# A change to a kernel

A Trainium2 kernel in raw Bass. Each change is traced through the code before it is run; then its result is given, and at the end why.

## The inputs

The reference program's inputs, by name, type and shape:

~~~text
L0_attn_x: float32 [4, 2048, 512]
L0_attn_W_kv_down: float32 [512, 128]
L0_attn_W_k_up: float32 [128, 512]
L0_attn_W_v_up: float32 [128, 512]
L0_attn_W_q: float32 [512, 512]
L0_attn_W_q_rope: float32 [512, 32]
L0_attn_W_k_rope: float32 [128, 32]
L0_attn_W_o: float32 [512, 512]
L0_ffn_W_r: float32 [512, 512]
L0_ffn_W_k: float32 [512, 512]
L0_ffn_W_v: float32 [512, 512]
L0_ffn_mu_r: float32 [512]
L0_ffn_mu_k: float32 [512]
L0_c: float32 [4, 512]
L0_wmod: float32 [512, 3072]
~~~

## The kernel

This version passes the check below. Parts that the changes do not touch are left out, as marked.

~~~python
from contextlib import ExitStack
import concourse.bass as bass
from concourse import mybir
F32 = mybir.dt.float32
F32R = mybir.dt.float32r
BF16 = mybir.dt.bfloat16
ALU = mybir.AluOpType
ACT = mybir.ActivationFunctionType
AX_X = mybir.AxisListType.X
P = 128
NB, T, D = 4, 2048, 512
NH, HD, DR = 16, 32, 32
DC = 128
CH = 512
NCH = NB * T // CH
TCH = T // CH
NC = D // P
TB = CH // P
GH = P // HD
NG = NH // GH
NU = NG * NB
SCALE = (HD + DR) ** -0.5
EPS = 1e-5
MASKED = -1e30
def as_f32(ap):
    return ap.bitcast(F32)
def waits(eng, *pairs):
    pairs = [(sem, v if isinstance(v, int) else eng.snap(v)) for sem, v in pairs]
    for sem, v in pairs:
# ... lines 30 to 32 left out
    eng.sem_inc(mark, 1)
def three_pass(mm, out, stat, mov, first=True, last=True):
# ... lines 35 to 41 stand in the diff
        c_t = sb("c_t", [P, NC, NB], F32)
# ... lines 43 to 61 stand in the diff
        @block.scalar
# ... lines 63 to 68 stand in the diff
            pool.memset(keep["ident_b"][:], 0.0).then_inc(fill, 1)
            pool.memset(keep["mask_kq"][:], 0.0).then_inc(fill, 1)
            pool.memset(keep["mask_qk"][:], 0.0).then_inc(fill, 1)
            pool.wait_ge(fill, 4)
            for name in ("ident_f", "ident_b"):
                pool.affine_select(out=keep[name][:], in_=keep[name][:], compare_op=ALU.not_equal, fill=1.0,
                                   base=0, pattern=[[-1, P]], channel_multiplier=1).then_inc(filled, 1)
            pool.affine_select(out=keep["mask_kq"][:], in_=keep["mask_kq"][:], compare_op=ALU.is_ge, fill=MASKED,
                               base=0, pattern=[[1, P]], channel_multiplier=-1).then_inc(filled, 1)
            pool.affine_select(out=keep["mask_qk"][:], in_=keep["mask_qk"][:], compare_op=ALU.is_ge, fill=MASKED,
                               base=0, pattern=[[-1, P]], channel_multiplier=1).then_inc(filled, 1)
        @block.vector
        def _(dve):
            links = [0]
            def link(ins):
                links[0] += 1
                ins.then_inc(v_chain, 1)
                dve.wait_ge(v_chain, links[0])
            dve.memset(keep["minus_half"][:], -0.5)
            dve.memset(keep["ones32"][:], 1.0)
            link(dve.memset(keep["carry_flag"][:], 1.0))
            for n in range(0, NCH, TCH):
                dve.memset(keep["carry_flag"][:, n:n + 1], 0.0)
            dve.wait_ge(e_done, 1)
# ... lines 93 to 106 stand in the diff
            dve.scalar_tensor_tensor(out=gate[:], in0=gabs[:], scalar=0.25, in1=graw[:],
                                     op0=ALU.max, op1=ALU.mult).then_inc(gate_ready, 1)
        @block.tensor
# ... lines 110 to 138 stand in the diff
        rstd = sb("rstd", [P, TB], F32)
        xn = sb("xn", [P, TB, D], F32)
        h_f = sb("h_f", [P, NC, CH], F32)
        h = pair("h", [P, NC, CH])
# ... lines 143 to 156 stand in the diff
        grp_ready, hi_ready = sem("grp_ready"), sem("hi_ready")
        rot_mul, rot_sum, rot_hi, rot_lo = sem("rot_mul"), sem("rot_sum"), sem("rot_hi"), sem("rot_lo")
        taken = [sem(f"taken{s}") for s in range(4)]
        st_q, st_k, st_v, st_r = sem("st_q"), sem("st_k"), sem("st_v"), sem("st_r")
        GRP = ["qr", "c", "q0", "q1", "q2", "q3", "kr", "k0", "k1", "k2", "k3", "v0", "v1", "v2", "v3"]
        NGRP = len(GRP)
        IDX = {g: i for i, g in enumerate(GRP)}
        USES = [len(range(s, NGRP, 4)) for s in range(4)]
        HI = {g: i + 1 for i, g in enumerate(["c", "q0", "q1", "q2", "q3", "k0", "k1", "k2", "k3"])}
# ... lines 166 to 168 left out
        def bank_free(g, n):
            i = IDX[g]
# ... lines 171 to 195 stand in the diff
            to_v = scratch["v"].rearrange("(g n) p m c -> n p g m c", g=NG)
            to_r = [[scratch[a].rearrange("(g n) p t -> n p g t", g=NG) for a in pr]
                    for pr in (("qr_hi", "kr_hi"), ("qr_lo", "kr_lo"))]
            def body(n, load_x, load_tab):
                if load_x:
                    wait_alone(sp, xn_ready, TB * (n + 1) + TB, sp_mark)
                    sp.dma_start(x_sb[:], x_v[n + 2]).then_inc(x_in, 16)
                wait_alone(sp, hi_ready, len(HI) * n + HI["q3"], sp_mark)
                sp.dma_start(to["q_hi"][n], as_f32(q[0][:])).then_inc(st_q, 16)
# ... lines 205 to 208 left out
                sp.dma_start(to["q_lo"][n], as_f32(q[1][:])).then_inc(st_q, 16)
                wait_alone(sp, rot_hi, 2 * n + 2, sp_mark)
                if load_tab:
                    sp.dma_start(rot_tab[:], dram["rope"][n + 1]).then_inc(tab_in, 16)
                for j in range(2):
                    sp.dma_start(to_r[0][j][n], as_f32(rot[0][:, j, None, :]).broadcast_to([DR, NG, CH])).then_inc(st_r, 16)
                wait_alone(sp, rot_lo, 2 * n + 2, sp_mark)
                for j in range(2):
                    sp.dma_start(to_r[1][j][n], as_f32(rot[1][:, j, None, :]).broadcast_to([DR, NG, CH])).then_inc(st_r, 16)
                wait_alone(sp, hi_ready, len(HI) * n + HI["k3"], sp_mark)
                sp.dma_start(to["k_hi"][n], as_f32(k[0][:])).then_inc(st_k, 16)
                for g in ("k3", "k2", "k1", "k0"):
                    wait_alone(sp, *was_taken(g, n), sp_mark)
                sp.dma_start(to["k_lo"][n], as_f32(k[1][:])).then_inc(st_k, 16)
# ... lines 223 to 230 left out
                sp.wait_ge(s, per * NCH + 1)
        @block.vector
# ... lines 233 to 242 stand in the diff
                    dve.bn_stats(stats[:, m, :], x_sb[:, m, :]).then_inc(bn_done, 1)
                wait_alone(dve, bn_done, TB * n + TB, dve_mark)
# ... lines 245 to 247 left out
                dve.tensor_scalar(veps[:], mv[:, :, 1], EPS, None, ALU.add).then_inc(veps_done, 1)
            def normalise(n, reuse):
# ... lines 250 to 252 left out
                for m in range(TB):
                    dve.tensor_scalar(xn[:, m, :], x_sb[:, m, :], mv[:, m, 0:1], rstd[:, m:m + 1],
                                      ALU.subtract, ALU.mult).then_inc(xn_ready, 1)
            def modulate(n, reuse):
                for c in range(NC):
# ... lines 258 to 260 left out
                    dve.tensor_scalar(h_f[:, c, :], ps_t[:, c, :], keep["mod"][:, 1, c, bass.ds(n, 1)],
                                      keep["mod"][:, 0, c, bass.ds(n, 1)], ALU.mult, ALU.add).then_inc(hf_ready, 1)
            def rotate(g, j, n, reuse):
                if j == 0:
                    dve.wait_ge(tab_in, 16 * n + 16)
# ... lines 266 to 274 left out
            def low_part(g, dst, hi, n, store, per):
# ... lines 276 to 279 left out
                dve.tensor_tensor(dst, ps[:, b, :], as_f32(hi), ALU.subtract).then_inc(taken[b], 1)
# ... lines 281 to 302 left out
            body(NCH - 1, False, True)
        @block.scalar
# ... lines 305 to 313 stand in the diff
                for c in range(NC):
                    act.wait_ge(hf_ready, NC * n + c + 1)
                    act.copy(h[0][:, c, :], h_f[:, c, :]).then_inc(hhi_ready, 1)
            def high_part(g, dst, n, store, per):
# ... lines 318 to 320 left out
                act.copy(dst, ps[:, IDX[g] % 4, :]).then_inc(hi_ready, 1)
            def rotary_high(j, n):
                act.wait_ge(rot_sum, 2 * n + j + 1)
                act.wait_ge(st_r, 64 * n + 1)
                act.copy(rot[0][:, j, :], rot_f[:, j, :]).then_inc(rot_hi, 1)
# ... lines 326 to 345 left out
        def _(pool):
# ... lines 347 to 368 left out
        def _(pe):
            mm = pe.matmul
            def transposes(n, reuse):
# ... lines 372 to 374 left out
                for c in range(NC):
                    for m in range(TB):
                        last = pe.transpose(ps_t[:, c, m * P:(m + 1) * P], xn[:, m, c * P:(c + 1) * P], keep["ident_f"][:])
                    last.then_inc(t_ready, 1)
            def over_channels(g, w, lo_col, width, n):
                pe.wait_ge(*bank_free(g, n))
                for c in range(NC):
                    last = three_pass(mm, ps[0:width, IDX[g] % 4, :],
                                      [a[:, c, lo_col:lo_col + width] for a in w], [a[:, c, :] for a in h],
                                      first=(c == 0), last=(c == NC - 1))
                last.then_inc(grp_ready, 1)
            def from_latent(g, stat, mov, width, n):
                pe.wait_ge(*bank_free(g, n))
                three_pass(mm, ps[0:width, IDX[g] % 4, :], stat, mov).then_inc(grp_ready, 1)
            def body(n, nxt):
                pe.wait_ge(hlo_ready, NC * n + NC)
                over_channels("qr", w_qr, 0, 2 * DR, n)
                over_channels("c", w_down, 0, DC, n)
                for g in range(3):
                    over_channels(f"q{g}", w_q, g * P, P, n)
                if nxt:
                    transposes(n + 1, True)
                over_channels("q3", w_q, 3 * P, P, n)
                pe.wait_ge(*was_taken("c", n))
                from_latent("kr", [a[:] for a in w_kr], [a[:] for a in ckv], 2 * DR, n)
                for g in range(NG):
# ... lines 401 to 407 stand in the diff
            body(NCH - 1, False)
STEPS = [TB * (j + 1) for j in range(TCH)]
FIRST = [sum(STEPS[:j]) for j in range(TCH)]
NSTEP = sum(STEPS)
RING = 4
SBANKS = 3
MBANKS = 3
SHARE_OF = ("TTTT", "GGGTGGGG", "GGGTGGGTGGGG", "GGGTGGGTGGGTGGGG")
# ... lines 416 to 429 left out
def max_schedule():
# ... lines 431 to 441 left out
    for j in range(TCH):
        last = max(s for s in plan if pieces[j][-1] in plan[s])
        plan[last + 1].append((j, "turn"))
    return plan
def attention(nc, keep, scratch):
    with ExitStack() as ctx:
        sb = lambda n, s, d: ctx.enter_context(nc.sbuf_tensor("att_" + n, s, d))
        sem = lambda n: ctx.enter_context(nc.semaphore("att_" + n))
        k_a = sb("k_a", [P, GH, T], F32R)
        k_b = sb("k_b", [2 * HD + 1, GH, T], F32R)
# ... lines 452 to 462 left out
        ps_o = ctx.enter_context(nc.psum_tensor("att_ps_o", [P, CH], F32))
        ps_d = ctx.enter_context(nc.psum_tensor("att_ps_d", [P, CH], F32))
        ps_m = ctx.enter_context(nc.psum_tensor("att_ps_m", [P, MBANKS, CH], F32))
# ... lines 466 to 481 left out
        ones_ready = sem("ones_ready")
# ... lines 483 to 510 left out
        def _(sp):
# ... lines 512 to 576 left out
        def _(act):
# ... lines 578 to 592 left out
            def take_output(u, j):
                act.wait_ge(pv_done, NSTEP * u + FIRST[j] + STEPS[j] + RING)
                act.wait_ge(o_ready, TCH * u + j + 1)
                act.copy(o_raw[:], ps_o[:]).then_inc(o_copied, 1)
# ... lines 597 to 605 left out
        @block.vector
        def _(dve):
# ... lines 608 to 614 stand in the diff
                    dve.wait_ge(piece_ready, seq + 1)
                    if item[1] == "turn":
# ... lines 617 to 619 left out
                    _, hh, r, kc = item
# ... lines 621 to 633 left out
            def body(u, nxt):
# ... lines 635 to 640 left out
                for s in range(NSTEP + 1):
                    items, extra = kept_items(s, nxt), extras[s]
                    for n in range(len(extra) + 1):
                        part = items[len(items) * n // (len(extra) + 1):len(items) * (n + 1) // (len(extra) + 1)]
                        if s == NSTEP:
                            part = items if n == 0 else []
                        maxima(u, part, place)
                        place += len(part)
# ... lines 649 to 653 left out
            body(NU - 1, False)
        @block.gpsimd
# ... lines 656 to 661 stand in the diff
                    c0 = CH - step_width(s)
                    new = probs[s % RING][:, :, c0:CH]
                    pool.wait_ge(probs_ready, heads_ready(u, s, GH - 1))
                    if len(steps) == 2:
                        pool.wait_ge(den_ready, len(CLOSED) * u + CLOSED.index(j) + 1)
                        pool.tensor_tensor(sum_g[:], probs[(FIRST[j] + steps[0]) % RING][:], new, ALU.add).then_inc(sum_added, 1)
                    else:
                        pool.wait_ge(sum_added, summed(u, j, steps[0]) - 1)
                        pool.tensor_tensor(sum_g[:, :, c0:CH], sum_g[:, :, c0:CH], new, ALU.add).then_inc(sum_added, 1)
            with pool.Fori(0, NU) as u:
                body(u)
        @block.tensor
# ... lines 674 to 680 stand in the diff
                j, bank = item[0], place % MBANKS
                if place >= MBANKS:
# ... lines 683 to 686 left out
                if item[1] == "turn":
                    pe.wait_ge(max_ready, TCH * u + j + 1)
                    pe.transpose(ps_m[0:GH * TB, bank, 0:P], row_max[:, j, :], keep["ident_f"][:]).then_inc(piece_ready, 1)
                    return
                _, hh, r, kc = item
# ... lines 692 to 700 left out
                last = mm(ps_m[:, bank, 0:width], q_a[j][:, hh, r * P:(r + 1) * P], keys, start=True, stop=(kc < j))
                if kc == j:
                    last = mm(ps_m[:, bank, width - P:width], keep["ident_b"][:], keep["mask_qk"][:], start=False, stop=True)
                last.then_inc(piece_ready, 1)
            def scores(u, j, i, hh):
# ... lines 706 to 718 left out
                last = mm(out[:, c0:CH], k_b[:, hh, i * P:(i + 1) * P], q_b[j][:, hh, c0:CH], start=False, stop=not diagonal)
                if diagonal:
                    last = mm(out[:, c0:c0 + P], keep["ident_b"][:], keep["mask_kq"][:], start=False, stop=True)
                last.then_inc(scores_ready, 1)
            def over_keys(out, stat, mov, start, stop, c0=0):
                for hh in range(GH):
                    last = mm(out[hh * HD:(hh + 1) * HD, c0:CH], stat(hh), mov[:, hh, c0:CH],
# ... lines 726 to 728 left out
            def weighted_values(u, j, i):
# ... lines 730 to 736 left out
                last = over_keys(ps_o, lambda hh: v[:, i // TB, i % TB, hh * HD:(hh + 1) * HD], probs[s % RING],
                                 start=(i == 0), stop=(i == STEPS[j] - 1), c0=c0)
                if SHARE_OF[j][i] == "T":
                    first = i == SHARE_OF[j].index("T")
                    if first:
                        pe.wait_ge(rden_ready, TB * (TCH * u + j + 1))
                    last = over_keys(ps_d, ones, probs[s % RING], start=first,
                                     stop=(j not in CLOSED and i == STEPS[j] - 1), c0=c0)
                last.then_inc(pv_done, 1)
            def close_denominators(u, j):
# ... lines 747 to 749 left out
                last = over_keys(ps_d, ones, sum_g, start=("T" not in SHARE_OF[j]), stop=True)
                last.then_inc(den_ready, 1)
            def body(u, nxt):
                place = NAHEAD
                before = None
                for s in range(NSTEP + 1):
# ... lines 756 to 760 left out
                    for n, part in enumerate(parts):
                        part()
# ... lines 763 to 765 left out
                    if DEN_AT.get(s) in CLOSED:
                        close_denominators(u, DEN_AT[s])
# ... lines 768 to 773 stand in the diff
def feedforward(nc, keep, dram, scratch, out):
    with ExitStack() as ctx:
        sb = lambda n, s, d: ctx.enter_context(nc.sbuf_tensor("ffn_" + n, s, d))
        sem = lambda n: ctx.enter_context(nc.semaphore("ffn_" + n))
        pair = lambda n, s: (sb(n + "_hi", s, F32R), sb(n + "_lo", s, F32R))
        w_o, w_r, w_k, w_v = (pair(n, [P, NC, D]) for n in ("w_o", "w_r", "w_k", "w_v"))
        mu = sb("mu", [P, 2, NC], F32)
        gate = sb("gate", [P, NB, 2, D], F32)
        att_f = sb("att_f", [P, NG, CH], F32)
        att = pair("att", [P, NG, CH])
        x_sb = sb("x_sb", [P, TB, D], F32)
        x1 = sb("x1", [P, TB, D], F32)
        x1_kept = sb("x1_kept", [P, TB, D], F32)
# ... lines 787 to 791 left out
        diff = sb("diff", [P, NC, CH], F32)
        mix_f = sb("mix_f", [P, 2, 2, CH], F32)
        mix_r, mix_k = pair("mix_r", [P, NC, CH]), pair("mix_k", [P, NC, CH])
        gate_r = sb("gate_r", [P, TB, D], F32)
        relu = sb("relu", [P, 2, CH], F32)
        act_f = sb("act_f", [P, 2, CH], F32)
# ... lines 798 to 806 stand in the diff
        taken = [sem(f"taken{s}") for s in range(4)]
        x1_ready, x1_copied = sem("x1_ready"), sem("x1_copied")
# ... lines 809 to 811 left out
        mix_ready, mix_hi, mix_lo = ([sem(f"{a}_{g}") for g in "rk"] for a in ("mix_ready", "mix_hi", "mix_lo"))
# ... lines 813 to 815 left out
        IDX = {g: i for i, g in enumerate(GRP)}
# ... lines 817 to 827 left out
            return (taken[m], 1) if isinstance(n, int) and n == 0 else was_taken(f"o{m}", n - 1)
        sp_mark, dve_mark, pool_mark = sem("sp_mark"), sem("dve_mark"), sem("pool_mark")
# ... lines 830 to 850 stand in the diff
            sp.dma_start(x_sb[:], x_v[1]).then_inc(x_in, 16)
            def body(n, ahead):
                if ahead:
                    wait_alone(sp, att_lo, NG * (n + 2), sp_mark)
                    sp.dma_start(att_f[:], att_v[n + 2]).then_inc(att_in, 16)
                    wait_alone(sp, x1_ready, TB * (n + 2), sp_mark)
                    sp.dma_start(x_sb[:], x_v[n + 2]).then_inc(x_in, 16)
                wait_alone(sp, y_ready, TB * n + TB + 1, sp_mark)
                sp.dma_start(y_v[n], x1_kept[:]).then_inc(y_stored, 16)
# ... lines 860 to 864 left out
        @block.vector
        def _(dve):
# ... lines 867 to 879 stand in the diff
                for m in range(TB):
                    dve.wait_ge(*o_ready(m, n))
                    dve.tensor_tensor(x1[:, m, :], ps[:, m, :], gate[:, bass.ds(b, 1), 0, :].rearrange("p o d -> p (o d)"),
                                      ALU.mult).then_inc(taken[m], 1)
            def layernorm(n):
                for m in range(TB):
                    dve.wait_ge(x1_ready, TB * n + m + 1)
                    dve.bn_stats(stats[:, m, :], x1[:, m, :]).then_inc(bn_done, 1)
# ... lines 888 to 891 left out
                dve.tensor_scalar(veps[:], mv[:, :, 1], EPS, None, ALU.add).then_inc(veps_done, 1)
            def normalise(n):
                dve.wait_ge(rstd_done, n + 1)
                for m in range(TB):
                    dve.tensor_scalar(xn[:, m, :], x1[:, m, :], mv[:, m, 0:1], rstd[:, m:m + 1],
                                      ALU.subtract, ALU.mult).then_inc(xn_ready, 1)
# ... lines 898 to 906 left out
                dve.tensor_scalar(h2[:, c, 1:1 + CH], ps_t[:, c, :], keep["mod"][:, 3, c, bass.ds(n, 1)],
                                  keep["mod"][:, 2, c, bass.ds(n, 1)], ALU.mult, ALU.add).then_inc(h2_ready, 1)
# ... lines 909 to 948 left out
            def value_out(n, m):
                dve.wait_ge(*ready(f"v{m}", n))
                dve.wait_ge(gate_ready, TB * n + m + 1)
                dve.tensor_tensor(gate_r[:, m, :], ps[:, m, :], gate_r[:, m, :], ALU.mult).then_inc(taken[m], 1)
            def body(n, nxt):
                if nxt:
                    attention_out(n + 1)
# ... lines 956 to 961 left out
                    carry(n + 1, True)
                    token_shift(n + 1, lambda m: value_out(n, m))
# ... lines 964 to 973 stand in the diff
            body(NCH - 1, False)
# ... lines 975 to 985 stand in the diff
                    act.copy(att[0][:, g, :], att_f[:, g, :]).then_inc(att_hi, 1)
            def mix_high(n, j):
                dst = (mix_r, mix_k)[j]
                for c in range(NC):
                    act.wait_ge(mix_ready[j], NC * n + c + 1)
                    act.copy(dst[0][:, c, :], mix_f[:, c % 2, j, :]).then_inc(mix_hi[j], 1)
            def keep_x1(n):
                act.wait_ge(y_stored, 16 * n + 1)
                for m in range(TB):
                    act.wait_ge(x1_ready, TB * n + m + 1)
                    act.copy(x1_kept[:, m, :], x1[:, m, :]).then_inc(x1_copied, 1)
            def key_high(n, m):
                act.wait_ge(actf_ready, NC * n + m + 1)
                act.copy(kact[0][:, m, :], act_f[:, m % 2, :]).then_inc(act_hi, 1)
            def body(n, nxt, after):
                for m in range(TB):
                    act.wait_ge(*ready(f"r{m}", n))
                    act.wait_ge(y_ready, TB * n + 1)
                    act.activation(gate_r[:, m, :], ps[:, m, :], ACT.Sigmoid).then_inc(taken[m], 1)
# ... lines 1005 to 1011 left out
                if nxt:
                    mix_high(n + 1, 0)
                    if after:
# ... lines 1015 to 1021 stand in the diff
            mix_high(0, 1)
# ... lines 1023 to 1027 left out
        def _(pool):
            def low_attention(n):
                for g in range(NG):
                    pool.wait_ge(att_hi, NG * n + g + 1)
                    pool.tensor_tensor(att[1][:, g, :], att_f[:, g, :], as_f32(att[0][:, g, :]), ALU.subtract).then_inc(att_lo, 1)
            def residual(n):
                for m in range(TB):
                    pool.wait_ge(x_in, 16 * n + 16)
                    pool.wait_ge(*o_taken(m, n))
                    pool.tensor_tensor(x1[:, m, :], x1[:, m, :], x_sb[:, m, :], ALU.add).then_inc(x1_ready, 1)
            def inv_std(n):
                pool.wait_ge(veps_done, n + 1)
                pool.tensor_tensor(rstd[:], veps[:], keep["minus_half"][:], ALU.pow).then_inc(rstd_done, 1)
# ... lines 1041 to 1068 left out
        def _(pe):
            mm = pe.matmul
            def token_rows(g, act_pair, w, m, n, low_ready):
                pe.wait_ge(*bank_free(g, n))
                for c in range(NC):
                    if m == 0:
                        pe.wait_ge(low_ready, NC * n + c + 1)
                    last = three_pass(mm, ps[:, m, :], [a[:, c, m * P:(m + 1) * P] for a in act_pair],
                                      [a[:, c, :] for a in w], first=(c == 0), last=(c == NC - 1))
                last.then_inc(grp_ready, 1)
            def attention_out(n, reuse):
                pe.wait_ge(att_lo, NG * n + NG)
                for m in range(TB):
                    if reuse:
                        pe.wait_ge(*bank_free(f"o{m}", n - 1))
                    for c in range(NG):
                        last = three_pass(mm, ps[:, m, :], [a[:, c, m * P:(m + 1) * P] for a in att],
                                          [a[:, c, :] for a in w_o], first=(c == 0), last=(c == NG - 1))
                    last.then_inc(grp_ready, 1)
            def transposes(n, reuse):
# ... lines 1089 to 1091 left out
                for c in range(NC):
                    for m in range(TB):
                        last = pe.transpose(ps_t[:, c, m * P:(m + 1) * P], xn[:, m, c * P:(c + 1) * P], keep["ident_f"][:])
                    last.then_inc(t_ready, 1)
            def keys(m, n):
                pe.wait_ge(*bank_free(f"k{m}", n))
                for c in range(NC):
                    last = three_pass(mm, ps[:, m, :], [a[:, c, m * P:(m + 1) * P] for a in w_k],
                                      [a[:, c, :] for a in mix_k], first=(c == 0), last=(c == NC - 1))
                last.then_inc(grp_ready, 1)
            def body(n, nxt):
                for m in range(TB):
                    token_rows(f"r{m}", mix_r, w_r, m, n, mix_lo[0])
                if nxt:
                    attention_out(n + 1, True)
                pe.wait_ge(mix_lo[1], NC * (n + 1))
                for m in range(NC):
                    keys(m, n)
                if nxt:
# ... lines 1111 to 1125 stand in the diff
            body(NCH - 1, False)
def rope_table():
    import numpy as np
    inv_freq = (np.float32(1.0) / np.float32(10000.0) ** (np.arange(0, DR, 2, dtype=np.float32) / np.float32(DR))).astype(np.float32)
    angle = np.outer(np.arange(T, dtype=np.float32), inv_freq).astype(np.float32).T
    cos, sin = np.cos(angle), np.sin(angle)
    rows = np.concatenate([cos, cos, -sin, sin], axis=0).astype(np.float32)
    chunks = rows.reshape(2 * DR, TCH, CH).transpose(1, 0, 2)
    return np.ascontiguousarray(np.tile(chunks, (NB, 1, 1)))
def adaln_block(nc, dram, out):
    def scratch_of(name, shape):
        return nc.dram_tensor(name, shape, F32, kind="Internal").ap()
    slots = NG * NCH
    scratch = {a: scratch_of("s_" + a, (slots, P, CH)) for a in ("q_hi", "q_lo", "k_hi", "k_lo", "o")}
    scratch["v"] = scratch_of("s_v", (slots, P, TB, P))
    scratch["gate"] = scratch_of("s_gate", (NB, 2, D))
    for a in ("qr_hi", "qr_lo", "kr_hi", "kr_lo"):
        scratch[a] = scratch_of("s_" + a, (slots, DR, CH))
    with ExitStack() as ctx:
        sb = lambda n, s, d: ctx.enter_context(nc.sbuf_tensor(n, s, d))
        keep = {
            "ident_f": sb("ident_f", [P, P], F32), "ident_b": sb("ident_b", [P, P], BF16),
            "mask_kq": sb("mask_kq", [P, P], BF16), "mask_qk": sb("mask_qk", [P, P], BF16),
            "ones32": sb("ones32", [P, HD], F32), "minus_half": sb("minus_half", [P, TB], F32),
# ... lines 1150 to 1157 stand in the diff
    "x": "L0_attn_x", "w_down": "L0_attn_W_kv_down", "w_kup": "L0_attn_W_k_up", "w_vup": "L0_attn_W_v_up",
    "w_q": "L0_attn_W_q", "w_qr": "L0_attn_W_q_rope", "w_kr": "L0_attn_W_k_rope", "w_o": "L0_attn_W_o",
    "w_r": "L0_ffn_W_r", "w_k": "L0_ffn_W_k", "w_v": "L0_ffn_W_v", "mu_r": "L0_ffn_mu_r", "mu_k": "L0_ffn_mu_k",
    "c": "L0_c", "wmod": "L0_wmod",
}
def kernel(**inputs):
# ... lines 1164 to 1168 left out
    arrays, dram = {}, {}
    for short, name in _INS.items():
        a = _np.ascontiguousarray(inputs[name])
        arrays[f"in_{short}_dram"] = a
        dram[short] = nc.dram_tensor(f"in_{short}_dram", a.shape, _mybir.dt.from_np(a.dtype), kind="ExternalInput").ap()
    table = rope_table()
    arrays["rope_dram"] = table
    dram["rope"] = nc.dram_tensor("rope_dram", table.shape, _mybir.dt.float32, kind="ExternalInput").ap()
# ... lines 1177 to 1180 left out
~~~

## The check

Each version is built for the chip and then run in the instruction-level simulator with its race detector on. The run must end, and the outputs must be finite and agree with the reference within bounds. A version can fail by a data race, a semaphore race, a deadlock, NaN or inf, wrong values, a read of memory that it has not written, or a refusal by the build. The simulator fills memory that was never written with NaN and refuses most reads of bytes that still belong to an earlier tile.

## Change 1, to the kernel above

~~~diff
--- before.py
+++ after.py
@@ -35,7 +35,7 @@
     mm(out, stat[0], mov[0], start=first, stop=False)
     mm(out, stat[1], mov[0], start=False, stop=False)
     return mm(out, stat[0], mov[1], start=False, stop=last)
-def setup(nc, keep, dram, scratch):
+def setup(nc, keep, dram, scratch, prj):
     with ExitStack() as ctx:
         sb = lambda n, s, d: ctx.enter_context(nc.sbuf_tensor("mod_" + n, s, d))
         sem = lambda n: ctx.enter_context(nc.semaphore("mod_" + n))
@@ -43,19 +43,22 @@
         e_t = sb("e_t", [P, NC, NB], F32)
         s_t = sb("s_t", [P, NC, NB], F32)
         wmod = sb("wmod", [P, NC, 6 * D], F32)
+        rows = sb("rows", [NB, 4, D], F32)
         graw, gabs, gate = (sb(n, [NB, 2, D], F32) for n in ("graw", "gabs", "gate"))
-        ps_col = ctx.enter_context(nc.psum_tensor("mod_ps_col", [P, 6 * NC, NB], F32))
-        ps_row = ctx.enter_context(nc.psum_tensor("mod_ps_row", [NB, 2, D], F32))
+        ps_col = ctx.enter_context(nc.psum_tensor("mod_ps_col", [P, 4, NC, NB], F32))
+        ps_row = ctx.enter_context(nc.psum_tensor("mod_ps_row", [NB, 6, D], F32))
         c_in, w_in = sem("c_in"), sem("w_in")
         e_done, v_chain, s_ready = sem("e_done"), sem("v_chain"), sem("s_ready")
         col_ready, row_ready, gate_ready, gate_stored = sem("col_ready"), sem("row_ready"), sem("gate_ready"), sem("gate_stored")
-        fill, filled = sem("fill"), sem("filled")
+        fill, filled, rows_ready = sem("fill"), sem("filled"), sem("rows_ready")
+        w_hi, w_lo = sem("w_hi"), sem("w_lo")
         block = ctx.enter_context(nc.Block())
         @block.sync
         def _(sp):
             for c in range(NC):
                 sp.dma_start(c_t[:, c, :], dram["c"][:, c * P:(c + 1) * P].rearrange("b p -> p b"), allow_slow_non_contiguous=True).then_inc(c_in, 16)
             sp.dma_start(wmod[:], dram["wmod"].rearrange("(c p) n -> p c n", p=P)).then_inc(w_in, 16)
+            load_projection(sp, dram, prj)
             sp.wait_ge(gate_ready, 1)
             sp.dma_start(scratch["gate"], gate[:]).then_inc(gate_stored, 16)
             sp.wait_ge(gate_stored, 16)
@@ -63,6 +66,9 @@
         def _(act):
             act.wait_ge(c_in, 16 * NC)
             nc.scalar.activation(e_t[:], c_t[:], ACT.Exp, scale=-1.0).then_inc(e_done, 1)
+            act.wait_ge(prj["w_in"], 16 * WEIGHT_LOADS)
+            for raw, (hi, lo) in prj["weights"]:
+                act.copy(hi[:], raw[:]).then_inc(w_hi, 1)
         @block.gpsimd
         def _(pool):
             pool.memset(keep["ident_f"][:], 0.0).then_inc(fill, 1)
@@ -93,14 +99,20 @@
             link(dve.tensor_scalar(e_t[:], e_t[:], 1.0, None, ALU.add))
             link(dve.reciprocal(e_t[:], e_t[:]))
             dve.tensor_tensor(s_t[:], c_t[:], e_t[:], ALU.mult).then_inc(s_ready, 1)
-            dve.wait_ge(col_ready, 1)
-            for part, (idx, plus) in enumerate(((0, 0.0), (1, 1.0), (3, 0.0), (4, 1.0))):
+            for i, (raw, (hi, lo)) in enumerate(prj["weights"]):
+                dve.wait_ge(w_hi, i + 1)
+                dve.tensor_tensor(lo[:], raw[:], as_f32(hi[:]), ALU.subtract).then_inc(w_lo, 1)
+            for i, part in enumerate(COLUMN_PARTS):
+                dve.wait_ge(row_ready, i + 1)
+                dve.tensor_copy(rows[:, i, :], ps_row[:, part, :]).then_inc(rows_ready, 1)
+            for i, plus in enumerate((0.0, 1.0, 0.0, 1.0)):
+                dve.wait_ge(col_ready, i + 1)
                 for b in range(NB):
-                    dve.tensor_scalar(keep["mod"][:, part, :, b * TCH:(b + 1) * TCH],
-                                      ps_col[:, idx * NC:(idx + 1) * NC, b:b + 1].broadcast_to([P, NC, TCH]),
-                                      plus, None, ALU.add)
-            dve.wait_ge(row_ready, 1)
-            link(dve.tensor_copy(graw[:], ps_row[:]))
+                    dve.tensor_scalar(keep["mod"][:, i, :, b * TCH:(b + 1) * TCH],
+                                      ps_col[:, i, :, b:b + 1].broadcast_to([P, NC, TCH]), plus, None, ALU.add)
+            dve.wait_ge(row_ready, 6)
+            link(dve.tensor_copy(graw[:, 0, :], ps_row[:, 2, :]))
+            link(dve.tensor_copy(graw[:, 1, :], ps_row[:, 5, :]))
             link(dve.scalar_tensor_tensor(out=gabs[:], in0=graw[:], scalar=-1.0, in1=graw[:], op0=ALU.mult, op1=ALU.max))
             link(dve.tensor_scalar(graw[:], graw[:], 0.0, 2.0, ALU.is_ge, ALU.mult))
             link(dve.tensor_scalar(graw[:], graw[:], -1.0, None, ALU.add))
@@ -110,29 +122,52 @@
         def _(pe):
             pe.wait_ge(w_in, 16)
             pe.wait_ge(s_ready, 1)
-            for i in range(6 * NC):
-                for c in range(NC):
-                    mm = pe.matmul(ps_col[:, i, :], wmod[:, c, i * P:(i + 1) * P], s_t[:, c, :],
+            for part in COLUMN_PARTS + (2, 5):
+                for c in range(NC):
+                    mm = pe.matmul(ps_row[:, part, :], s_t[:, c, :], wmod[:, c, part * D:(part + 1) * D],
                                    start=(c == 0), stop=(c == NC - 1))
-            mm.then_inc(col_ready, 1)
-            for j, part in enumerate((2, 5)):
-                for c in range(NC):
-                    mm = pe.matmul(ps_row[:, j, :], s_t[:, c, :], wmod[:, c, part * D:(part + 1) * D],
-                                   start=(c == 0), stop=(c == NC - 1))
-            mm.then_inc(row_ready, 1)
-def projection(nc, keep, dram, scratch):
+                mm.then_inc(row_ready, 1)
+            pe.wait_ge(filled, 4)
+            for i in range(4):
+                pe.wait_ge(rows_ready, i + 1)
+                for c in range(NC):
+                    mm = pe.transpose(ps_col[:, i, c, :], rows[:, i, c * P:(c + 1) * P], keep["ident_f"][0:NB, 0:NB])
+                mm.then_inc(col_ready, 1)
+COLUMN_PARTS = (0, 1, 3, 4)
+WEIGHT_LOADS = 10
+def load_projection(sp, dram, prj):
+    w_in, x_v = prj["w_in"], dram["x"].rearrange("b (t m p) d -> (b t) p m d", m=TB, p=P)
+    sp.dma_start(prj["x_sb"][:], x_v[0]).then_inc(prj["x_in"], 16)
+    (draw, _), (qrraw, _), (wraw, _), (krraw, _), (upraw, _) = prj["weights"]
+    sp.dma_start(draw[:], dram["w_down"].rearrange("(c p) n -> p c n", p=P)).then_inc(w_in, 16)
+    qr = dram["w_qr"].rearrange("(c p) n -> p c n", p=P)
+    sp.dma_start(qrraw[:, :, 0:DR], qr).then_inc(w_in, 16)
+    sp.dma_start(qrraw[:, :, DR:DR + DR // 2], qr[:, :, DR // 2:]).then_inc(w_in, 16)
+    sp.dma_start(qrraw[:, :, DR + DR // 2:], qr[:, :, 0:DR // 2]).then_inc(w_in, 16)
+    sp.dma_start(wraw[:], dram["w_q"].rearrange("(c p) n -> p c n", p=P)).then_inc(w_in, 16)
+    sp.dma_start(krraw[:, 0:DR], dram["w_kr"]).then_inc(w_in, 16)
+    sp.dma_start(krraw[:, DR:DR + DR // 2], dram["w_kr"][:, DR // 2:]).then_inc(w_in, 16)
+    sp.dma_start(krraw[:, DR + DR // 2:], dram["w_kr"][:, 0:DR // 2]).then_inc(w_in, 16)
+    sp.dma_start(upraw[:, 0, :], dram["w_kup"]).then_inc(w_in, 16)
+    sp.dma_start(upraw[:, 1, :], dram["w_vup"]).then_inc(w_in, 16)
+    sp.dma_start(prj["rot_tab"][:], dram["rope"][0]).then_inc(prj["tab_in"], 16)
+def projection_buffers(nc, ctx):
+    sb = lambda n, s, d: ctx.enter_context(nc.sbuf_tensor("prj_" + n, s, d))
+    pair = lambda n, s: (sb(n + "_hi", s, F32R), sb(n + "_lo", s, F32R))
+    weights = [(sb(n + "_raw", s, F32), pair(n, s)) for n, s in (
+        ("w_down", [P, NC, DC]), ("w_qr", [P, NC, 2 * DR]), ("w_q", [P, NC, D]), ("w_kr", [P, 2 * DR]), ("w_up", [P, 2, D]))]
+    prj = {"weights": weights, "x_sb": sb("x_sb", [P, TB, D], F32),
+           "rot_tab": sb("rot_tab", [2 * DR, CH], F32)}
+    for n in ("w_in", "x_in", "tab_in"):
+        prj[n] = ctx.enter_context(nc.semaphore("prj_" + n))
+    return prj
+def projection(nc, keep, dram, scratch, prj):
     with ExitStack() as ctx:
         sb = lambda n, s, d: ctx.enter_context(nc.sbuf_tensor("prj_" + n, s, d))
         sem = lambda n: ctx.enter_context(nc.semaphore("prj_" + n))
-        wraw = sb("wraw", [P, NC, D], F32)
-        draw = sb("draw", [P, NC, DC], F32)
-        qrraw = sb("qrraw", [P, NC, 2 * DR], F32)
-        upraw = sb("upraw", [P, 2, D], F32)
-        krraw = sb("krraw", [P, 2 * DR], F32)
         pair = lambda n, s: (sb(n + "_hi", s, F32R), sb(n + "_lo", s, F32R))
-        w_q, w_down, w_qr = pair("w_q", [P, NC, D]), pair("w_down", [P, NC, DC]), pair("w_qr", [P, NC, 2 * DR])
-        w_up, w_kr = pair("w_up", [P, 2, D]), pair("w_kr", [P, 2 * DR])
-        x_sb = sb("x_sb", [P, TB, D], F32)
+        w_down, w_qr, w_q, w_kr, w_up = (w for raw, w in prj["weights"])
+        x_sb, rot_tab, x_in, tab_in = (prj[n] for n in ("x_sb", "rot_tab", "x_in", "tab_in"))
         stats = sb("stats", [P, TB, 6], F32)
         mv = sb("mv", [P, TB, 2], F32)
         veps = sb("veps", [P, TB], F32)
@@ -143,14 +178,11 @@
         ckv = pair("ckv", [P, CH])
         q, k = pair("q", [P, NG, CH]), pair("k", [P, NG, CH])
         v_sb = sb("v_sb", [P, NG, TB, P], F32)
-        rot_tab = sb("rot_tab", [2 * DR, CH], F32)
         rot_a, rot_b = sb("rot_a", [DR, 2, CH], F32), sb("rot_b", [DR, 2, CH], F32)
         rot_f = sb("rot_f", [DR, 2, CH], F32)
         rot = pair("rot", [DR, 2, CH])
         ps_t = ctx.enter_context(nc.psum_tensor("prj_ps_t", [P, NC, CH], F32))
         ps = ctx.enter_context(nc.psum_tensor("prj_ps_proj", [P, 4, CH], F32))
-        w_in, w_hi, w_lo = sem("w_in"), sem("w_hi"), sem("w_lo")
-        x_in, tab_in = sem("x_in"), sem("tab_in")
         bn_done, mv_done, veps_done, rstd_done = sem("bn_done"), sem("mv_done"), sem("veps_done"), sem("rstd_done")
         xn_ready, t_ready, hf_ready = sem("xn_ready"), sem("t_ready"), sem("hf_ready")
         hhi_ready, hlo_ready = sem("hhi_ready"), sem("hlo_ready")
@@ -171,25 +203,11 @@
             return taken[i % 4], USES[i % 4] * n + i // 4 + 1
         def ready(g, n):
             return grp_ready, NGRP * n + IDX[g] + 1
-        weights = [(draw, w_down), (qrraw, w_qr), (wraw, w_q), (krraw, w_kr), (upraw, w_up)]
         sp_mark, dve_mark, pool_mark = sem("sp_mark"), sem("dve_mark"), sem("pool_mark")
         block = ctx.enter_context(nc.Block())
         @block.sync
         def _(sp):
             x_v = dram["x"].rearrange("b (t m p) d -> (b t) p m d", m=TB, p=P)
-            sp.dma_start(x_sb[:], x_v[0]).then_inc(x_in, 16)
-            sp.dma_start(draw[:], dram["w_down"].rearrange("(c p) n -> p c n", p=P)).then_inc(w_in, 16)
-            qr = dram["w_qr"].rearrange("(c p) n -> p c n", p=P)
-            sp.dma_start(qrraw[:, :, 0:DR], qr).then_inc(w_in, 16)
-            sp.dma_start(qrraw[:, :, DR:DR + DR // 2], qr[:, :, DR // 2:]).then_inc(w_in, 16)
-            sp.dma_start(qrraw[:, :, DR + DR // 2:], qr[:, :, 0:DR // 2]).then_inc(w_in, 16)
-            sp.dma_start(wraw[:], dram["w_q"].rearrange("(c p) n -> p c n", p=P)).then_inc(w_in, 16)
-            sp.dma_start(krraw[:, 0:DR], dram["w_kr"]).then_inc(w_in, 16)
-            sp.dma_start(krraw[:, DR:DR + DR // 2], dram["w_kr"][:, DR // 2:]).then_inc(w_in, 16)
-            sp.dma_start(krraw[:, DR + DR // 2:], dram["w_kr"][:, 0:DR // 2]).then_inc(w_in, 16)
-            sp.dma_start(upraw[:, 0, :], dram["w_kup"]).then_inc(w_in, 16)
-            sp.dma_start(upraw[:, 1, :], dram["w_vup"]).then_inc(w_in, 16)
-            sp.dma_start(rot_tab[:], dram["rope"][0]).then_inc(tab_in, 16)
             sp.wait_ge(xn_ready, TB)
             sp.dma_start(x_sb[:], x_v[1]).then_inc(x_in, 16)
             to = {a: scratch[a].rearrange("(g n) p t -> n p g t", g=NG) for a in ("q_hi", "q_lo", "k_hi", "k_lo")}
@@ -233,10 +251,6 @@
         def _(dve):
             for t in taken:
                 dve.sem_inc(t, 1)
-            dve.wait_ge(w_in, 16 * 10)
-            for i, (raw, (hi, lo)) in enumerate(weights):
-                dve.wait_ge(w_hi, i + 1)
-                dve.tensor_tensor(lo[:], raw[:], as_f32(hi[:]), ALU.subtract).then_inc(w_lo, 1)
             def layernorm(n):
                 dve.wait_ge(x_in, 16 * n + 16)
                 for m in range(TB):
@@ -305,9 +319,6 @@
         def _(act):
             for s in (st_q, st_k, st_v, st_r):
                 act.sem_inc(s, 1)
-            act.wait_ge(w_in, 16 * 10)
-            for raw, (hi, lo) in weights:
-                act.copy(hi[:], raw[:]).then_inc(w_hi, 1)
             def split_h(n, reuse):
                 if reuse:
                     act.wait_ge(*ready("q3", n - 1))
@@ -401,7 +412,6 @@
                     from_latent(f"k{g}", [a[:, 0, g * P:(g + 1) * P] for a in w_up], [a[:] for a in ckv], P, n)
                 for m in range(TB):
                     from_latent(f"v{m}", [a[:, m * P:(m + 1) * P] for a in ckv], [a[:, 1, :] for a in w_up], P, n)
-            pe.wait_ge(w_lo, len(weights))
             transposes(0, False)
             with pe.Fori(0, NCH - 1) as n:
                 body(n, True)
@@ -608,7 +618,6 @@
             dve.sem_inc(o_ready, 1)
             dve.sem_inc(o_stored, 1)
             dve.sem_inc(rden_ready, TB)
-            dve.memset(as_f32(k_b[2 * HD:2 * HD + 1, :, :]), 1.0).then_inc(ones_ready, 1)
             def maxima(u, items, place):
                 for n, item in enumerate(items):
                     j, seq, bank = item[0], NPIECE * u + place + n, (place + n) % MBANKS
@@ -656,6 +665,7 @@
         def _(pool):
             pool.sem_inc(sum_added, len(SHARES))
             pool.sem_inc(den_ready, 1)
+            pool.memset(as_f32(k_b[2 * HD:2 * HD + 1, :, :]), 1.0).then_inc(ones_ready, 1)
             def body(u):
                 for j, steps in SHARES:
                     s = FIRST[j] + steps[-1]
@@ -674,7 +684,6 @@
         def _(pe):
             mm = pe.matmul
             pe.sem_inc(pv_done, RING)
-            pe.wait_ge(ones_ready, 1)
             def loads(u):
                 return 6 * 16 * (u + 1)
             def maximum(unit, item, place, u):
@@ -768,6 +777,7 @@
                     before = (j, i)
             for place, item in enumerate(AHEAD):
                 maximum(0, item, place, 0)
+            pe.wait_ge(ones_ready, 1)
             with pe.Fori(0, NU - 1) as u:
                 body(u, True)
             body(NU - 1, False)
@@ -798,9 +808,10 @@
         ps_t = ctx.enter_context(nc.psum_tensor("ffn_ps_t2", [P, NC, CH], F32))
         ps = ctx.enter_context(nc.psum_tensor("ffn_ps_ffn", [P, 4, CH], F32))
         xn = diff
+        w_raw = (diff, x1, x1_kept, gate_r)
         kact = att
-        w_in, w_turned, w_hi, w_lo, mu_in, gate_in = (
-            sem(n) for n in ("w_in", "w_turned", "w_hi", "w_lo", "mu_in", "gate_in"))
+        w_in = [sem(f"w_in_{a}") for a in "orkv"]
+        w_turned, w_hi, w_lo, mu_in, gate_in = (sem(n) for n in ("w_turned", "w_hi", "w_lo", "mu_in", "gate_in"))
         att_in, x_in, y_stored = sem("att_in"), sem("x_in"), sem("y_stored")
         att_hi, att_lo = sem("att_hi"), sem("att_lo")
         grp_ready = sem("grp_ready")
@@ -830,21 +841,18 @@
         block = ctx.enter_context(nc.Block())
         @block.sync
         def _(sp):
-            sp.dma_start(mu[:, 0, :], dram["mu_r"].rearrange("(c p) -> p c", p=P), allow_slow_non_contiguous=True).then_inc(mu_in, 16)
-            sp.dma_start(mu[:, 1, :], dram["mu_k"].rearrange("(c p) -> p c", p=P), allow_slow_non_contiguous=True).then_inc(mu_in, 16)
             x_v = dram["x"].rearrange("b (t m p) d -> (b t) p m d", m=TB, p=P)
             y_v = out.rearrange("b (t m p) d -> (b t) p m d", m=TB, p=P)
             att_v = scratch["o"].rearrange("(g n) p t -> n p g t", g=NG)
-            sp.dma_start(gate[:], scratch["gate"][None].broadcast_to([P, NB, 2, D])).then_inc(gate_in, 16)
-            sp.dma_start(x_sb[:], x_v[0]).then_inc(x_in, 16)
             for i, name in enumerate(("w_o", "w_r", "w_k", "w_v")):
-                if i == 1:
-                    sp.wait_ge(w_lo, 1)
-                if i > 1:
-                    sp.wait_ge(w_turned, NC * (i - 1))
-                sp.dma_start(att_f[:], dram[name].rearrange("(c p) n -> p c n", p=P)).then_inc(w_in, 16)
-            sp.wait_ge(w_turned, NC * 3)
-            sp.dma_start(att_f[:], att_v[0]).then_inc(att_in, 16)
+                sp.dma_start(w_raw[i][:], dram[name].rearrange("(c p) n -> p c n", p=P)).then_inc(w_in[i], 16)
+                if i == 0:
+                    sp.dma_start(att_f[:], att_v[0]).then_inc(att_in, 16)
+                if i == 2:
+                    sp.dma_start(x_sb[:], x_v[0]).then_inc(x_in, 16)
+                    sp.dma_start(gate[:], scratch["gate"][None].broadcast_to([P, NB, 2, D])).then_inc(gate_in, 16)
+            sp.dma_start(mu[:, 0, :], dram["mu_r"].rearrange("(c p) -> p c", p=P), allow_slow_non_contiguous=True).then_inc(mu_in, 16)
+            sp.dma_start(mu[:, 1, :], dram["mu_k"].rearrange("(c p) -> p c", p=P), allow_slow_non_contiguous=True).then_inc(mu_in, 16)
             sp.wait_ge(att_lo, NG)
             sp.dma_start(att_f[:], att_v[1]).then_inc(att_in, 16)
             sp.wait_ge(x1_ready, TB)
@@ -867,13 +875,10 @@
             dve.sem_inc(x1_copied, 1)
             dve.sem_inc(y_ready, 1)
             dve.memset(h2[:], 0.0).then_inc(carry_ready, 1)
-            dve.wait_ge(w_hi, 1)
-            dve.tensor_tensor(w_o[1][:], att_f[:], as_f32(w_o[0][:]), ALU.subtract).then_inc(w_lo, 1)
-            for i, w in enumerate((w_r, w_k, w_v)):
-                dve.wait_ge(w_hi, i + 2)
-                dve.tensor_tensor(w[1][:], ps_t[:], as_f32(w[0][:]), ALU.subtract).then_inc(w_lo, 1)
-            dve.wait_ge(mu_in, 32)
-            dve.wait_ge(gate_in, 16)
+            def weight_low(i):
+                w = (w_o, w_r, w_k, w_v)[i]
+                dve.wait_ge(w_hi, i + 1)
+                dve.tensor_tensor(w[1][:], ps_t[:] if i else w_raw[0][:], as_f32(w[0][:]), ALU.subtract).then_inc(w_lo, 1)
             def attention_out(n):
                 b = n // TCH
                 dve.wait_ge(x1_copied, TB * n + 1)
@@ -964,10 +969,16 @@
                 else:
                     for m in range(TB):
                         value_out(n, m)
+            weight_low(0)
+            weight_low(1)
+            weight_low(2)
+            dve.wait_ge(gate_in, 16)
             attention_out(0)
             layernorm(0)
+            weight_low(3)
             normalise(0)
             carry(0, False)
+            dve.wait_ge(mu_in, 32)
             token_shift(0, lambda m: None)
             with dve.Fori(0, NCH - 1) as n:
                 body(n, True)
@@ -975,11 +986,6 @@
         @block.scalar
         def _(act):
             act.sem_inc(y_stored, 1)
-            act.wait_ge(w_in, 16)
-            act.copy(w_o[0][:], att_f[:]).then_inc(w_hi, 1)
-            for i, w in enumerate((w_r, w_k, w_v)):
-                act.wait_ge(w_turned, NC * (i + 1))
-                act.copy(w[0][:], ps_t[:]).then_inc(w_hi, 1)
             def split_attention(n):
                 act.wait_ge(att_in, 16 * n + 16)
                 for g in range(NG):
@@ -1015,7 +1021,12 @@
                         act.wait_ge(*ready("v3", n))
                         split_attention(n + 2)
                     mix_high(n + 1, 1)
+            act.wait_ge(w_in[0], 16)
+            act.copy(w_o[0][:], w_raw[0][:]).then_inc(w_hi, 1)
             split_attention(0)
+            for i, w in enumerate((w_r, w_k, w_v)):
+                act.wait_ge(w_turned, NC * (i + 1))
+                act.copy(w[0][:], ps_t[:]).then_inc(w_hi, 1)
             mix_high(0, 0)
             act.wait_ge(grp_ready, 4)
             split_attention(1)
@@ -1111,15 +1122,18 @@
                     transposes(n + 1, True)
                 for m in range(TB):
                     token_rows(f"v{m}", kact, w_v, m, n, act_lo)
-            for i in range(3):
-                pe.wait_ge(w_in, 16 * (i + 2))
-                pe.wait_ge(w_lo, i + 1)
+            for i in (1, 2, 3):
+                if i == 3:
+                    pe.wait_ge(w_lo, 1)
+                    attention_out(0, False)
+                pe.wait_ge(w_in[i], 16)
+                if i > 1:
+                    pe.wait_ge(w_lo, i)
                 for c in range(NC):
                     for m in range(NC):
-                        last = pe.transpose(ps_t[:, c, m * P:(m + 1) * P], att_f[:, m, c * P:(c + 1) * P], keep["ident_f"][:])
+                        last = pe.transpose(ps_t[:, c, m * P:(m + 1) * P], w_raw[i][:, m, c * P:(c + 1) * P], keep["ident_f"][:])
                     last.then_inc(w_turned, 1)
             pe.wait_ge(w_lo, 4)
-            attention_out(0, False)
             transposes(0, False)
             with pe.Fori(0, NCH - 1) as n:
                 body(n, True)
@@ -1150,8 +1164,10 @@
             "carry_flag": sb("carry_flag", [P, NCH], F32),
             "mod": sb("mod", [P, 4, NC, NCH], F32),
         }
-        setup(nc, keep, dram, scratch)
-        projection(nc, keep, dram, scratch)
+        with ExitStack() as first:
+            prj = projection_buffers(nc, first)
+            setup(nc, keep, dram, scratch, prj)
+            projection(nc, keep, dram, scratch, prj)
         attention(nc, keep, scratch)
         feedforward(nc, keep, dram, scratch, out)
 _INS = {
~~~

### Trace

1. The hunks in the diff's order.
- `setup`: takes `prj`; adds `rows` [4,4,512]; `ps_col` becomes [P,4,NC,NB]; `ps_row` becomes [NB,6,D]; new semaphores `rows_ready`, `w_hi`, `w_lo`.
- `setup` SP: issues the projection loads. ACT: the high weight parts. DVE: the low parts, `rows` copies, `keep["mod"]` from `ps_col`, `graw` from `ps_row`.
- `setup` PE: six row products, then sixteen transposes into `ps_col`.
- `load_projection`, `projection_buffers`: hold the moved loads, tensors and three semaphores. `projection` loses them and its `w_in`, `w_hi`, `w_lo` waits.
- Attention: the ones row of `k_b` moves to Pool; PE's `ones_ready` wait moves past the AHEAD maxima.
- Feedforward: weights are staged in `diff`, `x1`, `x1_kept`, `gate_r`, with one semaphore each; the orders on DVE, ACT and PE change.
- `adaln_block`: `first` wraps setup and projection.

2. PSUM size in setup. `ps_row` takes 6*512*4 = 12288 bytes, six banks. `ps_col` takes 4*4*4*4 = 256 bytes, all in one bank. The total is seven banks of eight. Each `ps_row[:, part, :]` is one bank, and a matmul of 512 fp32 columns fits it.

3. Row values. PE order is 0, 1, 3, 4, 2, 5, with one `row_ready` increment each. DVE copy i waits for i+1 and reads part 0, 1, 3, 4. Copy 0 may run while PE writes part 1, but in another bank. `graw` waits for 6 and reads parts 2 and 5, which are complete. The s_t operand is [128,4] and wmod is [128,512], giving 4 rows. The values fit.

4. Transposes. `rows[:, i, c*P:(c+1)*P]` is [4,128] and `ident_f[0:NB, 0:NB]` is 4x4, so the output is [128,4] at `ps_col[:, i, c, :]`. PE waits `filled` 4, which covers the identity, and `rows_ready` i+1, which covers the SBUF source. The bytes have a writer before their read.

5. Reads of `ps_col`. Does DVE read it while PE still writes it? DVE runs four copies, then for i=0 `dve.wait_ge(col_ready, i + 1)` passes at 1 and four `tensor_scalar` instructions read `ps_col[:, 0, :, b:b + 1]`. PE sends `col_ready` to 1 after the four transposes of i=0, needing `rows_ready` 1. It then goes on with i=1, 2, 3 with no wait on DVE except `rows_ready`.

6. The first trip by numbers: `rows_ready` = 4 is posted by copy 3. PE then starts the transposes of i=3 into byte range 192 to 255 of the bank. DVE's next instruction after copy 3 reads bytes 0 to 63 of that same bank, since `col_ready` is probably already 3. Middle trip i=1: DVE needs `col_ready` 2, and i=2 or i=3 may be in flight. Last trip i=3: `col_ready` 4 means PE has finished, so that read is safe.

7. Do disjoint bytes save it? All 128 partitions are written and read, so all four quadrants coincide. The Trainium skill page "PSUM — Partial Sum Buffer" says a TensorE write and a VectorE read of the same bank and quadrant at once is a collision, disjoint columns included, and that the guard must be per bank. Nothing between `col_ready` 1 and the i=3 transposes orders the two engines. The old code raised `col_ready` once, after all 24 column groups, so this overlap is new. This is a finding.

8. Weights in setup. ACT waits `prj["w_in"]` for 160; `load_projection` has ten increments of 16 (1 + 3 + 1 + 3 + 2). DVE low part i waits `w_hi` i+1. SP issues these loads before it waits on `gate_ready`, so DVE's detour cannot lock. The PE wait on `w_lo` is gone, but the producers stand in an earlier Block than the consumers. `x_in` and `tab_in` keep their counts of 16 and are waited for in projection.

9. Space. Alive in setup: wmod 48 KiB, rows 8 KiB, three gate tensors 12 KiB, projection buffers about 56 KiB. That stays well under the SBUF limit, and projection holds the same tensors as before.

10. Attention ones row. Pool memsets partition 64 of `k_b`, an SBUF write Pool may do. The AHEAD maxima now run before `ones_ready`; whether they read row 64 depends on `keys`, whose definition is left out. The score matmuls, with `k_b[:, hh, ...]` in full, come after the wait. Nothing printed fails here.

11. Feedforward staging. `x1` holds w_r until DVE's `attention_out(0)`. That follows `weight_low(2)`, hence `w_hi` 3, hence `w_turned` 8, so both w_r and w_k are transposed. `diff` holds w_o; ACT and DVE read it, and `normalise(0)` overwrites it after `weight_low(0)` and `layernorm(0)`. `gate_r` is overwritten by the sigmoid in ACT's body, after `w_turned` 12. `x1_kept` is free after `w_turned` 8.

12. Is there a cycle there? PE i=2 needs `w_lo` 2, and DVE reaches it without PE i=3. PE `attention_out(0)` needs `att_lo` 4, from Pool after ACT's `split_attention(0)`, which precedes ACT's weight loop. PE i=3 needs `w_lo` 3, given by `weight_low(2)` before DVE waits for anything from PE's output group. DVE `weight_low(3)` needs `w_hi` 4, from `w_turned` 12, after PE i=3. The order resolves. For `ps_t`, i=2 waits `w_lo` 2 and i=3 waits `w_lo` 3, and `w_lo` follows the `w_hi` copy, so both readers are done.

13. Weighing. Feedforward and the moved loads close on their waits. The unordered pair in setup comes first in the kernel: PE transposes of a later i against DVE's reads of an earlier i, in the single bank of `ps_col`. On the likely timing they overlap at i=3. The bytes are disjoint, so the values would not show it without a bank check. The forecast is a PSUM bank conflict in setup.

Verdict before the run: it fails with a data race (chance of passing: 14 in 100).

### Result

The version failed with a data race.

~~~text
PsumBankConflict: PSUM bank conflict (core 0): DVE READ(mod_ps_col) and the earlier PE WRITE(mod_ps_col) both use PSUM bank 0, partitions 0-31, and nothing orders them: the earlier instruction is PE instruction #40 and engine DVE is only synchronized with PE instructions through #28.
Prior Instruction I-215 :  PE Matmult out=[dt.float32@mod_ps_col_set+60:[[64, 128], [1, 4]]] in=[dt.float32@ident_f_set:[[128, 4], [1, 4]], dt.float32@mod_rows_set+1920:[[2048, 4], [1, 128]]] start_tensor_calc=True stop_tensor_calc=True is_transpose=True tile_size=(32, 128) tile_position=(0, 0)  update:S[mod_col_ready]++1
Current Instruction I-136 : DVE TensorScalarPtr wait:S[mod_col_ready]>=1 out=[dt.float32@mod_set:[[256, 128], [16, 4], [1, 4]]] in=[dt.float32@mod_ps_col_set:[[64, 128], [4, 4], [0, 4]], 0] op0=AluOpType.add reverse0=False op1=AluOpType.bypass reverse1=False apply_transpose=False is_tensor_scalar_addr=False is_scalar_tensor_tensor=False is_tensor_tensor_scan=False negate_second_output=False 
~~~

## Trying a fix

Steps 5 to 7 found this. Through #28 means 24 row matmuls plus four transposes, hence `col_ready` 1; #40 is the sixteenth transpose, at `mod_ps_col`+60 (i=3, c=3). The repair must make DVE wait for all four groups before its first read of that bank.

~~~diff
--- before.py
+++ after.py
@@ -106,6 +106,6 @@
                 dve.wait_ge(row_ready, i + 1)
                 dve.tensor_copy(rows[:, i, :], ps_row[:, part, :]).then_inc(rows_ready, 1)
+            dve.wait_ge(col_ready, 4)
             for i, plus in enumerate((0.0, 1.0, 0.0, 1.0)):
-                dve.wait_ge(col_ready, i + 1)
                 for b in range(NB):
                     dve.tensor_scalar(keep["mod"][:, i, :, b * TCH:(b + 1) * TCH],
~~~

With `col_ready` at 4 all sixteen transposes are done, and PE writes no more PSUM in setup. No cycle arises: PE needs only `filled` 4 and `rows_ready` 4, and DVE posts all four row copies before this wait. No count or space changes. What remains is a second fault hidden behind the first, in the attention lines left out or the reordered feedforward; the printed waits there close. Chance of passing: 85 in 100.

The patched version passed the check.

The run confirms the order; the patched version was not run on a chip. The patch cures the fault and gives up the per-part release. "must make DVE wait" is too strong: holding PE back until each read is done would also do. "PE needs only" leaves out `w_in` 16 and `s_ready` 1, met earlier. Some lines of attention and feedforward are left out, so the try's view of both rests on the printed waits alone.

## Why change 1 failed

The deciding rule, from the Trainium skill's page "PSUM — Partial Sum Buffer", is that two engines need an order per bank and quadrant, not per address. Before the change the single `mm.then_inc(col_ready, 1)` after the whole loop protected these reads.

On hardware the kernel could go wrong if the two accesses overlap in time: the same page reports an error status and wrong data, even at disjoint columns. The kernel was not run on a chip.

The trace in hindsight. The forecast was right. Steps 5 to 7 decided it, and steps 5 and 7 hold. Step 6 is loose in one place: the next DVE instruction does not read all of bytes 0 to 63. By the message it reads four 4-byte words per partition, 16 bytes apart, and only the four `tensor_scalar` instructions of i=0 together read all 64 bytes; the conflict is the same. The counts of seven banks, bytes 192 to 255, ten weight loads and about 56 KiB of projection buffers hold on recount. Step 8 rests on the order of two Blocks, whose boundary the printed lines do not define, and step 10 leaves `keys` open because its definition is left out. The failing result settles neither; the patched version, which keeps both changes, shows that the check accepts them. Step 13 names no second fault, and none showed once the first was mended. Its reason that "the values would not show it without a bank check" because the bytes are disjoint is false for a chip, where a colliding read can return wrong data at disjoint columns too.

To carry over. When a single completion signal for a PSUM tensor is split into one per part, add up the bytes to see whether the parts share a bank, and look at the partitions to see whether they share a quadrant of it. If they share both, the reader on another engine must wait for the last write to that bank and quadrant, even though its own part is finished, or the writer must be held back until the read is done.
